# A change to a kernel

A Trainium2 kernel in raw Bass. Each change is traced through the code before it is run; then its result is given, and at the end why.

## The inputs

From the reference program:

~~~python
kernel_name = 'mk_decoder_postln_d1_seqx_r8_e9cbe8'
~~~

The reference program's inputs, by name, type and shape:

~~~text
x: float32 [8, 128, 128]
ctx_1024: float32 [8, 128, 128]
L0_attn_qkv_w: float32 [384, 128]
L0_attn_qkv_b: float32 [384]
L0_attn_proj_w: float32 [128, 128]
L0_attn_proj_b: float32 [128]
L0_attn_rel_emb: float32 [16, 199, 8]
L0_xattn_wq: float32 [128, 128]
L0_xattn_wk: float32 [128, 128]
L0_xattn_wv: float32 [128, 128]
L0_xattn_wo: float32 [128, 128]
L0_ffn_router_w: float32 [64, 128]
L0_ffn_correction_bias: float32 [64]
L0_ffn_up_w: float32 [64, 128, 64]
L0_ffn_down_w: float32 [64, 64, 128]
L0_ffn_shared_up_w: float32 [128, 256]
L0_ffn_shared_down_w: float32 [256, 128]
~~~

## The kernel

This version passes the check below. Parts that the changes do not touch are left out, as marked.

~~~python
from contextlib import ExitStack
import concourse.bass as bass
from concourse import mybir
F32 = mybir.dt.float32
BF16 = mybir.dt.bfloat16
F16 = mybir.dt.float16
F32R = mybir.dt.float32r
ALU = mybir.AluOpType
ACT = mybir.ActivationFunctionType
AX = mybir.AxisListType
NB, L, D = 8, 128, 128
H, HD = 16, 8
NG, GH = 4, 4
MAX_REL = 100
NREL = 2 * MAX_REL - 1
REL0 = L - MAX_REL
NEG = 1.0e8
# ... lines 18 to 30 stand in the diff
NU = NB * NG
STAGES = 2 * NU
LT = 2
LV = LT + 1
# ... lines 35 to 53 stand in the diff
         + [f"bias{n}" for n in range(L // 4)]
         + ["kc0", "kc1"])
def by_vector(task):
    if task.startswith("bias"):
        i = 4 * int(task[4:])
        return i < REL0 or i >= MAX_REL
    return task in ("w_self", "rel", "v0", "v1")
def out_count(task, vector):
    return sum(by_vector(t) == vector for t in TASKS[:TASKS.index(task) + 1])
# ... lines 63 to 68 stand in the diff
    v = probs_by_vector(U)
    return v, sum(probs_by_vector(n) == v for n in range(U + 1))
def decoder_layer(nc, x, ctx_in, qkv_w, qkv_b, proj_w, proj_b, rel_emb, wq, wk, wv, wo,
                  router_w, corr, up_w, down_w, sh_up, sh_down, out):
    with ExitStack() as ctx:
        def sb(name, shape, dt=F32):
            return ctx.enter_context(nc.sbuf_tensor(name, shape, dt))
        def sem(name):
            return ctx.enter_context(nc.semaphore(name))
        ps = [ctx.enter_context(nc.psum_tensor(f"bank{n}", [128, 512], F32)) for n in range(8)]
        with ExitStack() as first:
            def sb1(name, shape, dt=F32):
                return first.enter_context(nc.sbuf_tensor(name, shape, dt))
# ... lines 82 to 88 left out
        w_hi = sb("w_hi", [128, 2, E * IM], F32R)
        w_lo = sb("w_lo", [128, 2, E * IM], F32R)
        x2_hi = sb("x2_hi", [128, NB * L], F32R)
        x2_lo = sb("x2_lo", [128, NB * L], F32R)
        sh_hi = sb("sh_hi", [128, 2, NSH * 128], F32R)
        sh_lo = sb("sh_lo", [128, 2, NSH * 128], F32R)
        with ExitStack() as second:
            def sb2(name, shape, dt=F32):
                return second.enter_context(nc.sbuf_tensor(name, shape, dt))
            k_bd = sb2("k_bd", [128, 2, 2, GH, L], F32R)
# ... lines 99 to 118 stand in the diff
        rel_raw = sb("rel_raw", [128, 2, D])
        qkvb_col = sb("qkvb_col", [128, 3])
        kb_col = sb("kb_col", [128, 1])
        vb_row = sb("vb_row", [128, D])
        pb_row = sb("pb_row", [128, D])
        corr_row = sb("corr_row", [128, E])
        shared = sb("shared", [128, 2, NSH * 128])
        w_t = sb("w_t", [128, 4, D])
        wc_t = sb("wc_t", [128, 4, D])
        rw_t = sb("rw_t", [128, E])
        rel_t = sb("rel_t", [128, 2 * L])
        x_t = sb("x_t", [128, NB * L])
        q_t = sb("q_t", [128, NB * L])
        kc_t = sb("kc_t", [128, NB * L])
        v_aug = sb("v_aug", [128, 2, NB, H, NV])
# ... lines 134 to 141 stand in the diff
        o_norm = sb("o_norm", [128, 2, D])
        on_t = sb("on_t", [128, 2, D])
        res = sb("res", [128, 2, D])
# ... lines 145 to 152 left out
        r_exp = sb("r_exp", [128, HB, E])
        r_one = sb("r_one", [128, HB, E])
        score = sb("score", [128, HB, E])
        biased = sb("biased", [128, HB, E])
# ... lines 157 to 162 left out
        masked = sb("masked", [128, HB, E])
        etop = sb("etop", [128, HB, 8])
        erep = sb("erep", [128, HB, E])
        chosen = sb("chosen", [128, HB, E])
        weight = sb("weight", [128, HB, E])
        wsum = sb("wsum", [128, HB])
# ... lines 169 to 177 stand in the diff
        y_mom = sb("y_mom", [128, HB, 2])
        y_ln = sb("y_ln", [128, HB])
        y_rstd = sb("y_rstd", [128, HB])
# ... lines 181 to 186 left out
        consts_made = sem("consts_made")
        pads_made = sem("pads_made")
# ... lines 189 to 193 left out
        lo_ready = sem("lo_ready")
# ... lines 195 to 198 left out
        pv_done = sem("pv_done")
        back_ready = sem("back_ready")
        ont_ready = sem("ont_ready")
        proj_ready = sem("proj_ready")
        xt_ready = sem("xt_ready")
        q_ready = sem("q_ready")
# ... lines 205 to 211 stand in the diff
        heads_split = sem("heads_split")
        qc_split = sem("qc_split")
        bank_zero = sem("bank_zero")
# ... lines 215 to 219 left out
        pt_out_v = sem("pt_out_v")
        on_ready = sem("on_ready")
        mom_ready = sem("mom_ready")
# ... lines 223 to 229 stand in the diff
        ymom_ready = sem("ymom_ready")
        y_done = sem("y_done")
        out_a = sem("out_a")
# ... lines 233 to 236 left out
        ont_out = sem("ont_out")
        rstd_ready = sem("rstd_ready")
        xt_out = sem("xt_out")
# ... lines 240 to 247 stand in the diff
        block = ctx.enter_context(nc.Block())
        def bank_of(task):
            return ps[PREP_BANKS[TASKS.index(task) % len(PREP_BANKS)]]
        def wait_split(eng, n):
            eng.wait_ge(w_split_v, min(n + 1, BY_POOL))
            if n >= BY_POOL:
                eng.wait_ge(w_split_p, n + 1 - BY_POOL)
        @block.sync
        def _(sp):
            sp.dma_start(w_raw[:, 0:3, :], qkv_w.rearrange("(c r) d -> r c d", r=128)).then_inc(ld["w"], 16)
            sp.dma_start(w_raw[:, 3, :], proj_w).then_inc(ld["w2"], 16)
            for f in range(2):
                sp.dma_start(x_tok[:, f * HB:(f + 1) * HB, :],
                             x[f * HB:(f + 1) * HB].rearrange("b i d -> i b d")).then_inc(ld[f"x{f}"], 16)
            sp.dma_start(qkvb_col[:, :], qkv_b.rearrange("(c r) -> r c", r=128),
                         allow_slow_non_contiguous=True).then_inc(ld["qkvb"], 16)
            rel_v = rel_emb.rearrange("h m d -> m h d")
            sp.dma_start(rel_raw[:, 0, :].rearrange("m (h d) -> m h d", h=H), rel_v[0:128]).then_inc(ld["rel"], 16)
            sp.dma_start(rel_raw[0:NREL - 128, 1, :].rearrange("m (h d) -> m h d", h=H),
                         rel_v[128:NREL]).then_inc(ld["rel2"], 16)
            sp.dma_start(ctx_tok[:, :, :], ctx_in.rearrange("b i d -> i b d")).then_inc(ld["ctx"], 16)
            sp.dma_start(vb_row[:, :], qkv_b[2 * D:3 * D].partition_broadcast(128)).then_inc(ld["vb"], 16)
            for n, w in enumerate((wq, wk, wv, wo)):
                sp.dma_start(wc_raw[:, n, :], w).then_inc(ld[f"c{n}"], 16)
            sp.dma_start(pb_row[:, :], proj_b.partition_broadcast(128)).then_inc(ld["pb"], 16)
            sp.dma_start(rw_raw[:, :], router_w).then_inc(ld["rw"], 16)
            sp.dma_start(corr_row[:, :], corr.partition_broadcast(128)).then_inc(ld["corr"], 16)
            sp.dma_start(shared[:, 0, :], sh_up).then_inc(ld["sup"], 16)
            sp.dma_start(shared[:, 1, :].rearrange("p (c d) -> p c d", c=NSH),
                         sh_down.rearrange("(c i) d -> i c d", c=NSH)).then_inc(ld["sdn"], 16)
            for n in range(NB):
                if n == 0:
                    sp.wait_ge(task_done, TASKS.index(f"bias{L // 4 - 1}") + 1)
                if n >= 2:
                    wait_split(sp, n - 2)
                way, cols = piece(n)
                if way == 0:
                    sp.dma_start(incoming[:, n % 2, :].rearrange("p (e i) -> p e i", i=IM),
                                 up_w[cols.start // IM:cols.stop // IM].rearrange("e d i -> d e i"))\
                        .then_inc(ld[f"piece{n % 2}"], 16)
                else:
                    sp.dma_start(incoming[:, n % 2, :].rearrange("p (c d) -> p c d", d=D),
# ... lines 290 to 295 stand in the diff
            sp.wait_ge(stored, 32)
        @block.gpsimd
        def _(pool):
            chain = [0]
            def link(ins):
                chain[0] += 1
                ins.then_inc(pool_chain, 1)
                pool.wait_ge(pool_chain, chain[0])
            link(nc.gpsimd.memset(ident[:, :], 0.0))
            nc.gpsimd.affine_select(out=ident[:, :], in_=ident[:, :], compare_op=ALU.not_equal, fill=1.0,
# ... lines 306 to 312 stand in the diff
            nc.gpsimd.affine_select(out=head_mask[:, :], in_=head_mask[:, :], compare_op=ALU.is_ge, fill=0.0,
                                    base=HD - 1, pattern=[[HD, H]], channel_multiplier=-1).then_inc(masks_made, 1)
            nc.gpsimd.memset(rel_t[:, :], 0.0).then_inc(pads_made, 1)
            nc.gpsimd.memset(v_aug[:, :, :, :, HD:NV], 1.0).then_inc(pads_made, 1)
            link(nc.gpsimd.memset(rel_mask[:, :], 0.0))
            link(nc.gpsimd.affine_select(out=rel_mask[:, :], in_=rel_mask[:, :], compare_op=ALU.is_ge, fill=-NEG,
                                         base=MAX_REL - 1, pattern=[[1, L]], channel_multiplier=-1))
            nc.gpsimd.affine_select(out=rel_mask[:, :], in_=rel_mask[:, :], compare_op=ALU.is_ge, fill=-NEG,
                                    base=MAX_REL - 1, pattern=[[-1, L]], channel_multiplier=1).then_inc(masks_made, 1)
            link(nc.gpsimd.memset(causal[:, :], 0.0))
            nc.gpsimd.affine_select(out=causal[:, :], in_=causal[:, :], compare_op=ALU.is_ge, fill=CAUSAL,
                                    base=0, pattern=[[-1, L]], channel_multiplier=1).then_inc(consts_made, 1)
            nc.gpsimd.memset(eps_col[:, :], EPS).then_inc(consts_made, 1)
            nc.gpsimd.memset(gscore[:, :, 8:16], -3.0e38).then_inc(consts_made, 1)
            nc.gpsimd.memset(glist[:, :, TOPG:8], -3.0e38).then_inc(consts_made, 1)
# ... lines 328 to 330 left out
            pool.wait_ge(task_done, TASKS.index("x1") + 1)
            nc.gpsimd.tensor_tensor(x_tok[:, :, :], x_tok[:, :, :],
                                    pb_row[:, :].unsqueeze(1).broadcast_to([128, NB, D]), ALU.add).then_inc(xb_made, 1)
            for B in range(2 * NB):
                b, r = B % NB, B % 2
                cols = slice(b * L, (b + 1) * L)
                if B >= 2:
                    pool.wait_ge(scores_ready, 4 * (B - 1))
                if B == 0:
                    pool.wait_ge(groups_made, 2)
                    pool.wait_ge(task_done, TASKS.index(f"bias{L * 3 // 16 - 1}") + 1)
                if B in (0, NB):
                    pool.wait_ge(heads_split, 2 if B == 0 else 3)
                for part, keys in enumerate((k_hi if B < NB else kc_hi, k_t if B < NB else kc_t)):
                    nc.gpsimd.tensor_tensor(k_bd[:, part, r], keys[:, cols].unsqueeze(1).broadcast_to([128, GH, L]),
                                            slot_mask[:, :].unsqueeze(2).broadcast_to([128, GH, L]),
                                            ALU.mult).then_inc(qk_ready, 1)
                if B >= NB:
                    pool.wait_ge(qc_split, b + 1)
                for part, queries in enumerate((q_hi, q_t)):
                    nc.gpsimd.tensor_tensor(q_bd[:, part, r], queries[:, cols].unsqueeze(1).broadcast_to([128, NG, L]),
                                            group_mask[:, :].unsqueeze(2).broadcast_to([128, NG, L]),
                                            ALU.mult).then_inc(qk_ready, 1)
                if B >= NB:
# ... lines 355 to 359 left out
                    way, cols = piece(b)
                    pool.wait_ge(ld[f"piece{b % 2}"], 16 * (b // 2 + 1))
                    nc.gpsimd.tensor_copy(w_hi[:, way, cols], incoming[:, b % 2]).then_inc(w_high, 1)
                    if b >= BY_POOL:
# ... lines 364 to 378 stand in the diff
                        cols = slice(b * L, (b + 1) * L)
                        pool.wait_ge(xt_out, NB + b + 1)
                        nc.gpsimd.tensor_tensor(x2_lo[:, cols], x2_t[:, cols], x2_hi[:, cols],
                                                ALU.subtract).then_inc(x2_split, 1)
                if k >= 0:
                    pool.wait_ge(hi_ready, k + 1)
                    if k >= R:
                        pool.wait_ge(down_done, k - R + 1)
                    nc.gpsimd.tensor_tensor(unit_lo[:, k % R], unit[:, k % 3], unit_hi[:, k % R],
                                            ALU.subtract).then_inc(lo_ready, 1)
        @block.tensor
        def _(pe):
            def start(task):
                n = TASKS.index(task)
# ... lines 393 to 396 left out
            def transposes(task, blocks, rows=128):
                start(task)
                for n, src in enumerate(blocks):
                    cols = src.shape[0]
# ... lines 401 to 460 left out
            pe.wait_ge(consts_made, 1)
            pe.wait_ge(pads_made, 4)
            def product(bank, w, act, first, last):
                for n, (a, b) in enumerate(((0, 0), (1, 0), (0, 1))):
                    ins = nc.tensor.matmul(bank, w[a], act[b], start=(first and n == 0), stop=(last and n == 2),
                                           skip_group_check=True)
                return ins
# ... lines 468 to 488 left out
            def wait_probs(U):
                v, n = probs_copied(U)
                pe.wait_ge(pt_out_v if v else pt_out_a, n)
            def transpose_probs(U):
# ... lines 493 to 495 left out
                for h4 in range(GH):
                    last = nc.tensor.transpose(ps[BP][:, h4 * L:(h4 + 1) * L],
                                               probs[:, U % 3, h4 * L:(h4 + 1) * L], ident[:, :])
                last.then_inc(probst_ready, 1)
            def values_of(U):
                B, g = U // NG, U % NG
# ... lines 502 to 504 left out
                for h4 in range(GH):
                    last = nc.tensor.matmul(ps[BO][32 * h4:32 * h4 + NV, g * L:(g + 1) * L],
                                            v_aug[:, B // NB, B % NB, g * GH + h4, :],
                                            probs_t[:, U % 3, h4 * L:(h4 + 1) * L], start=True, stop=True)
                last.then_inc(pv_done, 1)
            def back(B):
# ... lines 511 to 513 left out
                for g in range(NG):
                    last = nc.tensor.transpose(ps[BM][:, g * 128:(g + 1) * 128], o_t[:, B % 2, g * 128:(g + 1) * 128],
                                               ident[:, :])
                last.then_inc(back_ready, 1)
            def turn_outputs(B):
                pe.wait_ge(on_ready, B + 1)
                if B >= 2:
                    pe.wait_ge(xt_out, B - 1)
                if NG * B + M + TURN > CT[0]:
                    pe.wait_ge(ct_out, 1)
                nc.tensor.transpose(ps[BN][:, 0:128], o_norm[:, B % 2, :], ident[:, :]).then_inc(ont_ready, 1)
            def read_tokens(B):
                pe.wait_ge(qc_out, B + 1) if B < NB else pe.wait_ge(logit_exp, B - NB + 1)
            def output_projection(B):
                pe.wait_ge(ont_out, B + 1)
# ... lines 529 to 533 left out
                nc.tensor.matmul(ps[BX][:, 0:D], on_t[:, B % 2, :], w, start=True, stop=True)\
                    .then_inc(proj_ready, 1)
            def turn_tokens(B):
                pe.wait_ge(x_norm, B + 1)
                src = (x1_tok if B < NB else x2_tok)[:, B % NB, :]
                pe.wait_ge(ont_out, min(B + 2, 2 * NB))
                if NG * B + M + TOKENS > CT[0]:
                    pe.wait_ge(ct_out, 1)
                nc.tensor.transpose(ps[BN][:, 0:D], src, ident[:, :]).then_inc(xt_ready, 1)
            def use_tokens(B):
                b = B % NB
                pe.wait_ge(xt_out, B + 1)
                pe.wait_ge(mom_ready, min(B + 2, 2 * NB))
                if B == 2 * NB - 1:
                    read_tokens(B - 1)
                if B < NB:
                    nc.tensor.matmul(ps[BX][:, 0:L], wc_t[:, 0, :], x1_t[:, b % 2, :], start=True, stop=True)\
                        .then_inc(q_ready, 1)
                else:
# ... lines 553 to 593 stand in the diff
                if k == 0:
                    pe.wait_ge(ot_out, 2 * NB)
                if k == CH:
                    pe.wait_ge(ct_out, 2)
                if c >= 0:
                    w = [t[:, 1, c * 128:(c + 1) * 128] for t in (w_hi, w_lo)]
                else:
                    w = [t[:, 1, (c + NSH) * 128:(c + NSH + 1) * 128] for t in (sh_hi, sh_lo)]
                product(ps[(BO, BN)[f]][:, :], w, (unit_hi[:, k % R], unit_lo[:, k % R]), c == -NSH,
                        c == NPAIR - 1).then_inc(down_done, 1)
            def turn_y(f):
# ... lines 605 to 609 left out
                for n in range(HB):
                    last = nc.tensor.transpose(ps[BM][:, n * D:(n + 1) * D], y_t[:, n * L:(n + 1) * L], ident[:, :])
                last.then_inc(yback_ready, 1)
            for s in range(STEPS):
                k = s - MOE0
                if s < STAGES:
                    scores(s)
                if 0 <= k < 2 * CH:
# ... lines 618 to 625 stand in the diff
                        part((s - m) // NG)
                if 0 <= s - LT < STAGES:
                    transpose_probs(s - LT)
                if 0 <= s - LV < STAGES:
                    values_of(s - LV)
                if k == CH + LD + 2:
# ... lines 632 to 636 left out
        def _(act):
            chain = [0]
            def link(ins):
                chain[0] += 1
                ins.then_inc(a_chain, 1)
                act.wait_ge(a_chain, chain[0])
            act.preload_act_table_set("natural_log_exp_and_others")
            def done(task):
                act.wait_ge(task_done, TASKS.index(task) + 1)
                return bank_of(task)[:, :]
            nc.scalar.copy(x_t[:, 0:HT], done("x0")).then_inc(out_a, 1)
            nc.scalar.copy(x_t[:, HT:], done("x1")).then_inc(out_a, 1)
            act.wait_ge(ld["qkvb"], 16)
            nc.scalar.activation(q_t[:, 0:HT], done("q0"), ACT.Identity, bias=qkvb_col[:, 0:1]).then_inc(out_a, 1)
            nc.scalar.activation(q_t[:, HT:], done("q1"), ACT.Identity, bias=qkvb_col[:, 0:1]).then_inc(out_a, 1)
            link(nc.scalar.mul(kb_col[:, :], qkvb_col[:, 1:2], SCALE))
            for f in range(2):
                nc.scalar.activation(k_t[:, f * HT:(f + 1) * HT], done(f"k{f}"), ACT.Identity, bias=kb_col[:, :],
                                     scale=SCALE).then_inc(out_a, 1)
            nc.scalar.copy(wc_t[:, :, :].rearrange("p c d -> p (c d)"), done("w_cross")).then_inc(out_a, 1)
            nc.scalar.copy(ctx_t[:, 0:HT], done("ctx0")).then_inc(out_a, 1)
            nc.scalar.copy(ctx_t[:, HT:], done("ctx1")).then_inc(out_a, 1)
# ... lines 659 to 661 left out
            nc.scalar.copy(rw_t[:, :], done("w_router")[:, 0:E]).then_inc(out_a, 1)
            for n in range(L // 4):
                if not by_vector(f"bias{n}"):
                    nc.scalar.copy(pos[:, :, 4 * n:4 * n + 4],
                                   done(f"bias{n}").rearrange("p (i r) -> p r i", i=4)).then_inc(out_a, 1)
            nc.scalar.mul(kc_t[:, 0:HT], done("kc0"), SCALE).then_inc(out_a, 1)
            nc.scalar.mul(kc_t[:, HT:], done("kc1"), SCALE).then_inc(out_a, 1)
            act.wait_ge(consts_made, 4)
            def exps(U):
# ... lines 671 to 673 left out
                for h4 in range(GH):
                    last = nc.scalar.activation(probs[:, U % 3, h4 * L:(h4 + 1) * L],
                                                ps[BS[U % 3]][:, h4 * L:(h4 + 1) * L], ACT.Exp,
                                                bias=neg_max[:, U % 4, h4:h4 + 1])
                last.then_inc(exp_done, 1)
            def probs_out(U):
                act.wait_ge(probst_ready, U + 1)
                if U >= 3:
                    act.wait_ge(pv_done, U - 2)
                nc.scalar.copy(probs_t[:, U % 3, :], ps[BP][:, :]).then_inc(pt_out_a, 1)
            def outputs_out(B):
                act.wait_ge(pv_done, NG * (B + 1))
                if B >= 2:
                    act.wait_ge(back_ready, B - 1)
                nc.scalar.copy(o_t[:, B % 2, :], ps[BO][:, :]).then_inc(ot_out, 1)
            def turned_out(B):
# ... lines 690 to 692 left out
                nc.scalar.copy(on_t[:, B % 2, :], ps[BN][:, 0:128]).then_inc(ont_out, 1)
            def deviation(B):
                act.wait_ge(mom_ready, B + 1)
                link(nc.scalar.activation(ln_var[:, B % 2], moments[:, B % 2, 1:2], ACT.Ln, bias=eps_col[:, :]))
                nc.scalar.activation(rstd[:, B % 2], ln_var[:, B % 2], ACT.Exp, scale=-0.5).then_inc(rstd_ready, 1)
            def tokens_out(B):
# ... lines 699 to 705 left out
                if B >= NB:
                    nc.scalar.copy(x2_hi[:, b * L:(b + 1) * L], ps[BN][:, 0:D])
                nc.scalar.copy(dst, ps[BN][:, 0:D]).then_inc(xt_out, 1)
            def queries_out(B):
                b = B % NB
                if B < NB:
                    act.wait_ge(q_ready, b + 1)
                    act.wait_ge(qk_ready, 4 * (b + 1))
                    nc.scalar.activation(q_hi[:, b * L:(b + 1) * L].bitcast(F32R), ps[BX][:, 0:L], ACT.Identity)
                    nc.scalar.copy(qc_t[:, b * L:(b + 1) * L], ps[BX][:, 0:L]).then_inc(qc_out, 1)
                else:
                    act.wait_ge(logit_ready, b + 1)
                    if b in (HB, HB + 2):
                        act.wait_ge(exp_read, (b - HB) // 2 + 1)
                    nc.scalar.activation(r_exp[:, b % HB, :], ps[BX][:, 0:E], ACT.Exp, scale=-1.0)\
# ... lines 721 to 738 stand in the diff
                    act.wait_ge(yback_ready, 1)
                nc.scalar.copy(y_t[:, :], ps[(BO, BN)[f]][:, :]).then_inc(y_out_t, 1)
            def y_deviation(f):
                act.wait_ge(ymom_ready, f + 1)
                link(nc.scalar.activation(y_ln[:, :], y_mom[:, :, 1], ACT.Ln, bias=eps_col[:, :]))
                nc.scalar.activation(y_rstd[:, :], y_ln[:, :], ACT.Exp, scale=-0.5).then_inc(yrstd_ready, 1)
            for s in range(STEPS):
                k = s - MOE0
                for m, part in ((M - 1, outputs_out), (M + TURN + 1, turned_out), (M + TOKENS + 1, tokens_out),
# ... lines 748 to 753 stand in the diff
                    probs_out(s - LT)
                if s < STAGES:
                    exps(s)
                if 0 <= k < 2 * CH:
                    squares(k)
                if (s - M - PROJ - 1) % NG == 0 and 0 <= (s - M - PROJ - 1) // NG < 2 * NB:
                    deviation((s - M - PROJ - 1) // NG)
                if k == CH + LD:
                    y_copy(0)
                if k == CH + LD + 5:
# ... lines 764 to 767 left out
        def _(dve):
            chain = [0]
            def link(ins):
                chain[0] += 1
                ins.then_inc(v_chain, 1)
                dve.wait_ge(v_chain, chain[0])
            def mark(ins):
                chain[0] += 1
                ins.then_inc(v_chain, 1)
# ... lines 777 to 779 left out
            def done(task):
                dve.wait_ge(task_done, TASKS.index(task) + 1)
                return bank_of(task)[:, :]
            nc.vector.memset(ps[BO][:, :], 0.0).then_inc(bank_zero, 1)
            dve.wait_ge(masks_made, 1)
            nc.vector.tensor_reduce(slot_mask[:, :], head_mask[:, :].rearrange("p (g h) -> p h g", g=NG),
                                    AX.X, ALU.add).then_inc(groups_made, 1)
            nc.vector.tensor_reduce(group_mask[:, :], head_mask[:, :].rearrange("p (g h) -> p g h", g=NG),
                                    AX.X, ALU.add).then_inc(groups_made, 1)
            nc.vector.tensor_copy(w_t[:, :, :].rearrange("p c d -> p (c d)"), done("w_self")).then_inc(out_v, 1)
            dve.wait_ge(pads_made, 3)
            nc.vector.tensor_copy(rel_t[:, REL0:REL0 + NREL], done("rel")[:, 0:NREL]).then_inc(out_v, 1)
            def spread_queries(c):
                if c >= 2:
                    dve.wait_ge(task_done, TASKS.index(f"bias{8 * (c - 1) - 1}") + 1)
# ... lines 795 to 802 left out
            def values_out(half):
                nc.vector.tensor_tensor(v_aug[:, 0, half * HB:(half + 1) * HB, :, 0:HD],
                                        done(f"v{half}").rearrange("p (b h d) -> p b h d", b=HB, h=H),
                                        vb_row[:, :].rearrange("p (h d) -> p h d", h=H).unsqueeze(1)
                                        .broadcast_to([128, HB, H, HD]), ALU.add).then_inc(out_v, 1)
            def bias_out(n):
                nc.vector.tensor_tensor(pos[:, :, 4 * n:4 * n + 4], done(f"bias{n}").rearrange("p (i r) -> p r i", i=4),
                                        rel_mask[:, 4 * n:4 * n + 4].unsqueeze(1).broadcast_to([128, H * NB, 4]),
                                        ALU.add).then_inc(out_v, 1)
# ... lines 812 to 818 left out
            for n in range(L // 4):
# ... lines 820 to 823 left out
                if n == 10:
                    dve.wait_ge(out_a, out_count("k1", False))
                    split_heads(k_hi, k_t, slice(0, NB * L)).then_inc(heads_split, 1)
                if n == 17:
                    dve.wait_ge(spread_ready, 4)
                    split_heads(q_hi, q_t, slice(0, NB * L)).then_inc(heads_split, 1)
# ... lines 830 to 837 left out
            def probs_out(U):
                dve.wait_ge(probst_ready, U + 1)
                if U >= 3:
                    dve.wait_ge(pv_done, U - 2)
                nc.vector.tensor_copy(probs_t[:, U % 3, :], ps[BP][:, :]).then_inc(pt_out_v, 1)
# ... lines 843 to 851 left out
            def residual(B):
# ... lines 853 to 855 left out
                base = (x_tok if B < NB else x1_tok)[:, B % NB, :]
# ... lines 857 to 859 left out
            def layer_norm(B):
                dve.wait_ge(rstd_ready, B + 1)
                dst = (x1_tok if B < NB else x2_tok)[:, B % NB, :]
                nc.vector.tensor_scalar(dst, res[:, B % 2, :], moments[:, B % 2, 0:1], rstd[:, B % 2, :],
                                        ALU.subtract, ALU.mult).then_inc(x_norm, 1)
            def route(q, part):
                seqs = BATCHES[q][0]
                size, first = len(seqs), seqs[0] % HB
                all_n = slice(first, first + size)
                settle()
                if part == 0:
                    dve.wait_ge(logit_exp, seqs[-1] + 1)
# ... lines 872 to 897 left out
                if part == 8:
                    link(nc.vector.tensor_tensor(gkeep[:, all_n, :], grep[:, all_n, 0:EG],
                                                 gscore[:, all_n, 0:EG], ALU.not_equal))
                    mark(nc.vector.tensor_tensor(
                        masked[:, all_n, :].rearrange("p n (g e) -> p (n g) e", g=EG),
                        biased[:, all_n, :].rearrange("p n (g e) -> p (n g) e", g=EG),
                        gkeep[:, all_n, :].rearrange("p n g -> p (n g)").unsqueeze(2)
                        .broadcast_to([128, size * EG, ES]),
                        ALU.mult))
                if part == 9:
                    for n in range(first, first + size):
                        last = nc.vector.max(etop[:, n, :], masked[:, n, :])
                    mark(last)
                if part == 10:
                    for n in range(first, first + size):
                        last = nc.vector.match_replace(erep[:, n, :], etop[:, n, :], masked[:, n, :], 3.0e38)
                    link(last)
                    mark(nc.vector.tensor_tensor(chosen[:, all_n, :], erep[:, all_n, :], masked[:, all_n, :],
                                                 ALU.not_equal))
                if part == 11:
                    link(nc.vector.tensor_tensor(weight[:, all_n, :], score[:, all_n, :], chosen[:, all_n, :],
                                                 ALU.mult))
                    link(nc.vector.tensor_reduce(wsum[:, all_n], weight[:, all_n, :], AX.X, ALU.add))
                    link(nc.vector.tensor_scalar(wsum1[:, all_n], wsum[:, all_n], 1e-20, None, ALU.add))
# ... lines 922 to 938 stand in the diff
                    dve.wait_ge(shared_high, 1)
                    nc.vector.tensor_tensor(sh_lo[:, :, :], shared[:, :, :], sh_hi[:, :, :], ALU.subtract)
                way, cols = piece(n)
                nc.vector.tensor_tensor(w_lo[:, way, cols], incoming[:, n % 2], w_hi[:, way, cols],
# ... lines 943 to 963 stand in the diff
                        last = nc.vector.bn_stats(y_stats[:, n, :], y_res[:, n, :])
                    link(last)
                    for n in range(HB):
# ... lines 967 to 972 left out
                link(nc.vector.tensor_tensor(y_res[:, :, :].rearrange("p n d -> p (n d)"), ps[BM][:, :],
                                             x2_tok[:, f * HB:(f + 1) * HB, :].rearrange("p n d -> p (n d)"), ALU.add))
            def y_norm(f):
                dve.wait_ge(yrstd_ready, f + 1)
                for n in range(HB):
                    last = nc.vector.tensor_scalar(y_out[:, f * HB + n, :], y_res[:, n, :], y_mom[:, n, 0:1],
                                                   y_rstd[:, n:n + 1], ALU.subtract, ALU.mult)
                last.then_inc(y_done, 1)
            for s in range(STEPS):
                k = s - MOE0
                for m, part in ((M + BACK + 1, normalise), (M + PROJ + 1, residual), (M + NORM, layer_norm)):
                    if (s - m) % NG == 0 and 0 <= (s - m) // NG < 2 * NB:
                        part((s - m) // NG)
                if s < STAGES:
                    maxima(s)
                if 0 <= s - LT < STAGES and probs_by_vector(s - LT):
# ... lines 989 to 997 stand in the diff
                if (s - M - USE - 3) % NG == 0 and 0 <= (s - M - USE - 3) // NG < NB:
                    b = (s - M - USE - 3) // NG
                    dve.wait_ge(qc_out, b + 1)
                    nc.vector.tensor_tensor(q_t[:, b * L:(b + 1) * L], q_t[:, b * L:(b + 1) * L],
                                            q_hi[:, b * L:(b + 1) * L], ALU.subtract).then_inc(qc_split, 1)
                if (s - NG * NB - 2) % NG == 0 and 0 <= (s - NG * NB - 2) // NG < BY_POOL:
                    split_weights((s - NG * NB - 2) // NG)
                if k == CH + LD + 3:
                    y_residual(0, 0)
                if k == CH + LD + 4:
# ... lines 1008 to 1015 stand in the diff
_INS = ["x", "ctx_1024", "L0_attn_qkv_w", "L0_attn_qkv_b", "L0_attn_proj_w", "L0_attn_proj_b", "L0_attn_rel_emb",
        "L0_xattn_wq", "L0_xattn_wk", "L0_xattn_wv", "L0_xattn_wo", "L0_ffn_router_w", "L0_ffn_correction_bias",
        "L0_ffn_up_w", "L0_ffn_down_w", "L0_ffn_shared_up_w", "L0_ffn_shared_down_w"]
def kernel(**inputs):
# ... lines 1020 to 1025 left out
    for name in _INS:
        a = _np.ascontiguousarray(inputs[name])
        arrays[f"in_{name}"] = a
        args.append(nc.dram_tensor(f"in_{name}", a.shape, _mybir.dt.from_np(a.dtype), kind="ExternalInput").ap())
    args.append(nc.dram_tensor("out_0", (NB, L, D), F32, kind="ExternalOutput").ap())
# ... lines 1031 to 1033 left out
~~~

## The check

Each version is built for the chip and then run in the instruction-level simulator with its race detector on. The run must end, and the outputs must be finite and agree with the reference within bounds. A version can fail by a data race, a semaphore race, a deadlock, NaN or inf, wrong values, a read of memory that it has not written, or a refusal by the build. The simulator fills memory that was never written with NaN and refuses most reads of bytes that still belong to an earlier tile.

## Change 1, to the kernel above

~~~diff
--- before.py
+++ after.py
@@ -18,13 +18,13 @@
 CAUSAL = -1.0e30
 SCALE = float(HD) ** -0.5
 EPS = 1e-5
+TINY = 1e-18
 E, TOPK, EG, TOPG = 64, 8, 8, 4
 ES = E // EG
 IM = 64
 NPAIR = E // 2
 NSH = 2
 ROUTE_SCALE = 2.5
-LO = 4096.0
 HB = 4
 HT = HB * L
 NV = HD + 1
@@ -35,19 +35,24 @@
 M = LV + NG + 1
 MOE0 = STAGES + LV
 CH = NPAIR + NSH
+ROOTS, ROOT_RING = 2, 5
+ROOT_SETS = NPAIR // ROOTS
 LD = 4
 STEPS = MOE0 + 2 * CH + LD
 R = LD + 1
 PARTS = 14
 BACK, TURN, PROJ, TOKENS, USE = 0, 2, 4, 8, 10
 NORM = 7
-BATCHES = [(range(0, 2), 2), (range(2, 4), 3.5), (range(4, 8), 0.875)]
+BATCHES = [(range(0, 2), 2), (range(2, 4), 3.5), (range(4, 8), 1.2)]
 ROUTE0 = [NG * (NB + seqs[-1]) + M + USE + 2 for seqs, _ in BATCHES]
-CT = [ROUTE0[1] + 5, ROUTE0[2] + 17]
+def part_step(q, part):
+    return ROUTE0[q] + int(min(part, PARTS - 2) / BATCHES[q][1]) + (part == PARTS - 1)
+ROOTS_AT = [part_step(q, PARTS - 1) for q in range(len(BATCHES))]
+CT = [ROOTS_AT[1], ROOTS_AT[2] + 1]
 BY_POOL = 6
 REST2 = 2 * NB
 BS, BX, BP, BO, BM, BN = (1, 4, 0), 2, 3, 5, 6, 7
-BH, BC = (0, 1), (3, 4)
+BH = (0, 1, 3, 4)
 PREP_BANKS = [0, 1, 2, 3, 4, 6, 7]
 TASKS = (["w_self", "x0", "x1", "q0", "q1", "rel", "k0", "k1", "v0", "v1", "w_cross", "ctx0", "ctx1",
           "vc0", "vc1", "w_router"]
@@ -63,6 +68,9 @@
 def piece(n):
     size = 2 * E * IM // NB
     return n // (NB // 2), slice(n % (NB // 2) * size, (n % (NB // 2) + 1) * size)
+def units_before(sets):
+    f, m = sets // ROOT_SETS, sets % ROOT_SETS
+    return f * CH + (NSH + m * ROOTS if m else 0)
 def probs_by_vector(U):
     return U % (2 if U < NU else 4) == 0
 def probs_copied(U):
@@ -99,20 +107,20 @@
             q_bd = sb2("q_bd", [128, 2, 2, NG, L], F32R)
             kc_hi = sb2("kc_hi", [128, NB * L])
             incoming = sb2("incoming", [128, 2, 2 * E * IM // NB])
-        relu_sb = sb("relu_sb", [128, HT])
-        sq = sb("sq", [128, 2, HT])
+            probs = sb2("probs", [128, 3, 512])
+            probs_t = sb2("probs_t", [128, 3, 512])
+        roots = sb("roots", [128, ROOT_RING, ROOTS, HT])
+        scaled = sb("scaled", [128, 3, HT])
         unit = sb("unit", [128, 3, HT])
         unit_hi = sb("unit_hi", [128, R, HT], F32R)
         unit_lo = sb("unit_lo", [128, R, HT], F32R)
         ident = sb("ident", [128, 128])
         identb = sb("identb", [128, 128], BF16)
-        ident_h = sb("ident_h", [128, 128], F16)
         head_mask = sb("head_mask", [128, H])
         slot_mask = sb("slot_mask", [128, GH])
         group_mask = sb("group_mask", [128, NG])
         rel_mask = sb("rel_mask", [128, L])
         causal = sb("causal", [128, L], BF16)
-        select = sb("select", [128, NPAIR, 2, IM], F16)
         x_tok = sb("x_tok", [128, NB, D])
         ctx_tok = sb("ctx_tok", [128, NB, D])
         rw_raw = sb("rw_raw", [E, D])
@@ -134,8 +142,6 @@
         k_hi = sb("k_hi", [128, NB * L])
         q_hi = sb("q_hi", [128, NB * L])
         qc_t = q_t
-        probs = sb("probs", [128, 3, 512])
-        probs_t = sb("probs_t", [128, 3, 512])
         neg_max = sb("neg_max", [128, 4, GH])
         o_t = sb("o_t", [128, 2, 512])
         rden = sb("rden", [128, 2, H])
@@ -169,9 +175,11 @@
         wsum1 = sb("wsum1", [128, HB])
         wrec = sb("wrec", [128, HB])
         comb = sb("comb", [128, HB, E])
-        comb_rest = sb("comb_rest", [128, HB, E])
-        comb_split = sb("comb_split", [128, HB, 2, E], F16)
-        comb_t = sb("comb_t", [128, NB * L], F16)
+        comb_ln, root0, root_inv, root_sum = r_one, biased, erep, masked
+        root = sb("root", [128, HB, E])
+        root_t = sb("root_t", [E, NB * L])
+        tiny_col = sb("tiny_col", [128, 1])
+        root_dram = nc.dram_tensor("root_dram", (E, NB * L), F32, kind="Internal").ap()
         y_t = sb("y_t", [128, HT])
         y_res = sb("y_res", [128, HB, D])
         y_stats = sb("y_stats", [128, HB, 6])
@@ -205,7 +213,8 @@
         logit_ready = sem("logit_ready")
         ct_ready = sem("ct_ready")
         h_ready = sem("h_ready")
-        c_ready = sem("c_ready")
+        roots_kept = sem("roots_kept")
+        roots_here = [sem(f"roots_here{n}") for n in range(ROOT_RING)]
         down_done = sem("down_done")
         y_ready = sem("y_ready")
         yback_ready = sem("yback_ready")
@@ -223,7 +232,8 @@
         x_norm = sem("x_norm")
         exp_read = sem("exp_read")
         comb_ready = sem("comb_ready")
-        unit_ready = sem("unit_ready")
+        root_ready = sem("root_ready")
+        root_newton = sem("root_newton")
         hi_ready = sem("hi_ready")
         w_split_v = sem("w_split_v")
         x2_split = sem("x2_split")
@@ -240,8 +250,7 @@
         qc_out = sem("qc_out")
         logit_exp = sem("logit_exp")
         ct_out = sem("ct_out")
-        relu_ready = sem("relu_ready")
-        sq_ready = sem("sq_ready")
+        scaled_ready = sem("scaled_ready")
         y_out_t = sem("y_out_t")
         yrstd_ready = sem("yrstd_ready")
         stored = sem("stored")
@@ -290,6 +299,22 @@
                                  down_w.rearrange("(c e) i d -> (e i) c d", e=2)[:, cols.start // D:cols.stop // D])\
                         .then_inc(ld[f"piece{n % 2}"], 16)
             for f in range(2):
+                cols = slice(f * HT, (f + 1) * HT)
+                sp.wait_ge(ct_out, f + 1)
+                if f == 0:
+                    wait_split(sp, NB - 1)
+                    sp.wait_ge(pv_done, STAGES)
+                sp.dma_start(root_dram[:, cols], root_t[:, cols]).then_inc(roots_kept, 16)
+                sp.wait_ge(roots_kept, 16 * (f + 1))
+                for m in range(ROOT_SETS):
+                    n = f * ROOT_SETS + m
+                    if n >= ROOT_RING:
+                        sp.wait_ge(scaled_ready, units_before(n - ROOT_RING + 1))
+                    some = root_dram[2 * ROOTS * m:2 * ROOTS * (m + 1), cols].rearrange("(c e) t -> e c t", e=2)
+                    for e in range(2):
+                        sp.dma_start(roots[e * IM:(e + 1) * IM, n % ROOT_RING], some[e].partition_broadcast(IM))\
+                            .then_inc(roots_here[n % ROOT_RING], 16)
+            for f in range(2):
                 sp.wait_ge(y_done, f + 1)
                 sp.dma_start(out[f * HB:(f + 1) * HB].rearrange("b i d -> i b d"),
                              y_out[:, f * HB:(f + 1) * HB, :]).then_inc(stored, 16)
@@ -306,7 +331,7 @@
                                     base=0, pattern=[[-1, 128]], channel_multiplier=1).then_inc(ident_made, 1)
             pool.wait_ge(ident_made, 1)
             nc.gpsimd.tensor_copy(identb[:, :], ident[:, :]).then_inc(pads_made, 1)
-            nc.gpsimd.tensor_copy(ident_h[:, :], ident[:, :]).then_inc(pads_made, 1)
+            nc.gpsimd.memset(tiny_col[:, :], TINY).then_inc(pads_made, 1)
             link(nc.gpsimd.memset(head_mask[:, :], 1.0))
             link(nc.gpsimd.affine_select(out=head_mask[:, :], in_=head_mask[:, :], compare_op=ALU.is_ge, fill=0.0,
                                          base=0, pattern=[[-HD, H]], channel_multiplier=1))
@@ -364,15 +389,6 @@
                         pool.wait_ge(w_high, b + 1)
                         nc.gpsimd.tensor_tensor(w_lo[:, way, cols], incoming[:, b % 2], w_hi[:, way, cols],
                                                 ALU.subtract).then_inc(w_split_p, 1)
-                if B < NB:
-                    n = NPAIR // NB
-                    some, at = select[:, B * n:(B + 1) * n], -2 * B * n
-                    link(nc.gpsimd.memset(some, 0.0))
-                    link(nc.gpsimd.affine_select(out=some, in_=some, compare_op=ALU.not_equal, fill=1.0, base=at,
-                                                 pattern=[[-2, n], [-1, 2], [0, IM]], channel_multiplier=1))
-                    nc.gpsimd.affine_select(out=some, in_=some, compare_op=ALU.not_equal, fill=1.0 / LO,
-                                            base=at - E, pattern=[[-2, n], [-1, 2], [0, IM]],
-                                            channel_multiplier=1).then_inc(consts_made, 1)
             for k in range(-1, 2 * CH):
                 if k in (-1, REST2):
                     for b in range(0 if k < 0 else HB, HB if k < 0 else NB):
@@ -553,41 +569,28 @@
                     nc.tensor.matmul(ps[BX][:, 0:E], x2_t[:, b * L:(b + 1) * L], rw_t[:, :],
                                      start=True, stop=True).then_inc(logit_ready, 1)
             def turn_weights(f):
-                pe.wait_ge(comb_ready, f + 2)
+                pe.wait_ge(root_ready, f + 2)
                 pe.wait_ge(ont_out, min((CT[f] - M - TURN) // NG + 1, 2 * NB))
                 pe.wait_ge(xt_out, min((CT[f] - M - TOKENS) // NG + 1, 2 * NB))
                 for n in range(HB):
-                    last = nc.tensor.transpose(ps[BN][:, n * 64:(n + 1) * 64].bitcast(F16),
-                                               comb_split[:, n, :, :].rearrange("p s e -> p (s e)"), ident_h[:, :])
+                    last = nc.tensor.transpose(ps[BN][0:E, n * L:(n + 1) * L], root[:, n, :], ident[:, :])
                 last.then_inc(ct_ready, 1)
             def expert_up(k):
                 f, c = k // CH, k % CH - NSH
-                if k >= 2:
-                    pe.wait_ge(relu_ready, k - 1)
+                if k >= len(BH):
+                    pe.wait_ge(scaled_ready, k - len(BH) + 1)
                 if c == -NSH:
                     pe.wait_ge(x2_split, (f + 1) * HB)
                 if k == 0:
                     wait_split(pe, NB - 1)
                     pe.wait_ge(exp_done, STAGES)
+                    wait_probs(STAGES - 1)
                 if c >= 0:
                     w = [t[:, 0, c * 128:(c + 1) * 128] for t in (w_hi, w_lo)]
                 else:
                     w = [t[:, 0, (c + NSH) * 128:(c + NSH + 1) * 128] for t in (sh_hi, sh_lo)]
-                product(ps[BH[k % 2]][:, :], w, [t[:, f * HT:(f + 1) * HT] for t in (x2_hi, x2_lo)],
+                product(ps[BH[k % len(BH)]][:, :], w, [t[:, f * HT:(f + 1) * HT] for t in (x2_hi, x2_lo)],
                         True, True).then_inc(h_ready, 1)
-            def spread_weights(k):
-                f, c = k // CH, k % CH - NSH
-                if c >= 0:
-                    n = f * NPAIR + c
-                    if n >= 2:
-                        pe.wait_ge(unit_ready, k - 1 if c >= 2 else k - 1 - NSH)
-                    if c == 0:
-                        pe.wait_ge(ct_out, f + 1)
-                    if n == 0:
-                        wait_probs(STAGES - 1)
-                        pe.wait_ge(consts_made, 4 + NB)
-                    nc.tensor.matmul(ps[BC[n % 2]][:, :], select[:, c].rearrange("p e i -> p (e i)"),
-                                     comb_t[:, f * HT:(f + 1) * HT], start=True, stop=True).then_inc(c_ready, 1)
             def expert_down(k):
                 f, c = k // CH, k % CH - NSH
                 pe.wait_ge(lo_ready, k + 1)
@@ -618,8 +621,6 @@
                     expert_up(k)
                 if s in CT:
                     turn_weights(CT.index(s))
-                if 0 <= k < 2 * CH:
-                    spread_weights(k)
                 for m, part in ((M + BACK, back), (M + TURN, turn_outputs), (M + PROJ, output_projection),
                                 (M + TOKENS, turn_tokens), (M + USE, use_tokens)):
                     if (s - m) % NG == 0 and 0 <= (s - m) // NG < 2 * NB:
@@ -721,18 +722,21 @@
                         .then_inc(logit_exp, 1)
             def weights_out(f):
                 act.wait_ge(ct_ready, f + 1)
-                nc.scalar.copy(comb_t[:, f * HT:(f + 1) * HT], ps[BN][:, 0:HT // 2].bitcast(F16)).then_inc(ct_out, 1)
+                nc.scalar.copy(root_t[:, f * HT:(f + 1) * HT], ps[BN][0:E, :]).then_inc(ct_out, 1)
+            def first_roots(q):
+                seqs = BATCHES[q][0]
+                at = slice(seqs[0] % HB, seqs[0] % HB + len(seqs))
+                act.wait_ge(comb_ready, q + 1)
+                link(nc.scalar.activation(comb_ln[:, at, :], comb[:, at, :], ACT.Ln, bias=tiny_col[:, :]))
+                nc.scalar.activation(root0[:, at, :], comb_ln[:, at, :], ACT.Exp, scale=0.5).then_inc(root_newton, 1)
             def squares(k):
-                act.wait_ge(h_ready, k + 1)
-                if k == 0:
-                    wait_split(act, NB - 1)
-                else:
-                    act.wait_ge(sq_ready, k)
-                nc.scalar.activation(relu_sb[:, :], ps[BH[k % 2]][:, :], ACT.Relu).then_inc(relu_ready, 1)
-                if k >= 2:
-                    act.wait_ge(unit_ready, k - 1)
-                act.wait_ge(relu_ready, k + 1)
-                nc.scalar.activation(sq[:, k % 2], relu_sb[:, :], ACT.Square).then_inc(sq_ready, 1)
+                act.wait_ge(scaled_ready, k + 1)
+                if k >= 3:
+                    act.wait_ge(lo_ready, k - 2)
+                if k >= R:
+                    act.wait_ge(down_done, k - R + 1)
+                nc.scalar.activation(unit[:, k % 3], scaled[:, k % 3], ACT.Square)
+                nc.scalar.activation(unit_hi[:, k % R], scaled[:, k % 3], ACT.Square).then_inc(hi_ready, 1)
             def y_copy(f):
                 act.wait_ge(down_done, (f + 1) * CH)
                 if f == 1:
@@ -748,6 +752,8 @@
                                 (M + USE + 1, queries_out)):
                     if (s - m) % NG == 0 and 0 <= (s - m) // NG < 2 * NB:
                         part((s - m) // NG)
+                if s in ROOTS_AT:
+                    first_roots(ROOTS_AT.index(s))
                 if s in CT:
                     weights_out(CT.index(s))
                 if 0 <= s - LT < STAGES and not probs_by_vector(s - LT):
@@ -922,17 +928,22 @@
                     mark(nc.vector.reciprocal(wrec[:, all_n], wsum1[:, all_n]))
                 if part == 12:
                     if q >= 2:
-                        dve.wait_ge(ct_ready, 1)
+                        dve.wait_ge(root_newton, q)
                     for n in range(first, first + size):
                         last = nc.vector.tensor_scalar(comb[:, n, :], weight[:, n, :], wrec[:, n:n + 1], ROUTE_SCALE,
                                                        ALU.mult, ALU.mult)
-                    mark(last)
+                    last.then_inc(comb_ready, 1)
                 if part == 13:
-                    link(nc.vector.tensor_copy(comb_split[:, all_n, 0, :], comb[:, all_n, :]))
-                    link(nc.vector.tensor_tensor(comb_rest[:, all_n, :], comb[:, all_n, :], comb_split[:, all_n, 0, :],
-                                                 ALU.subtract))
-                    nc.vector.tensor_scalar(comb_split[:, all_n, 1, :], comb_rest[:, all_n, :], LO, None, ALU.mult)\
-                        .then_inc(comb_ready, 1)
+                    dve.wait_ge(root_newton, q + 1)
+                    link(nc.vector.reciprocal(root_inv[:, all_n, :], root0[:, all_n, :]))
+                    link(nc.vector.tensor_tensor(root_sum[:, all_n, :], comb[:, all_n, :], root_inv[:, all_n, :],
+                                                 ALU.mult))
+                    link(nc.vector.tensor_tensor(root_inv[:, all_n, :], root_sum[:, all_n, :], root0[:, all_n, :],
+                                                 ALU.add))
+                    if q >= 2:
+                        dve.wait_ge(ct_ready, 1)
+                    nc.vector.scalar_tensor_tensor(root[:, all_n, :], root_inv[:, all_n, :], 0.5, chosen[:, all_n, :],
+                                                   ALU.mult, ALU.mult).then_inc(root_ready, 1)
             def split_weights(n):
                 dve.wait_ge(w_high, n + 1)
                 if n == 0:
@@ -943,21 +954,18 @@
                                         ALU.subtract).then_inc(w_split_v, 1)
             def units(k):
                 f, c = k // CH, k % CH - NSH
-                dve.wait_ge(sq_ready, k + 1)
+                dve.wait_ge(h_ready, k + 1)
                 if k >= 3:
-                    dve.wait_ge(lo_ready, k - 2)
+                    dve.wait_ge(hi_ready, k - 2)
+                h = ps[BH[k % len(BH)]][:, :]
                 if c >= 0:
-                    n = f * NPAIR + c
-                    dve.wait_ge(c_ready, n + 1)
-                    ins = nc.vector.tensor_tensor(unit[:, k % 3], ps[BC[n % 2]][:, :], sq[:, k % 2], ALU.mult)
+                    n = f * ROOT_SETS + c // ROOTS
+                    dve.wait_ge(roots_here[n % ROOT_RING], 32 * (n // ROOT_RING + 1))
+                    ins = nc.vector.scalar_tensor_tensor(scaled[:, k % 3], h, 0.0, roots[:, n % ROOT_RING, c % ROOTS],
+                                                         ALU.max, ALU.mult)
                 else:
-                    ins = nc.vector.tensor_copy(unit[:, k % 3], sq[:, k % 2])
-                ins.then_inc(unit_ready, 1)
-            def units_high(k):
-                dve.wait_ge(unit_ready, k + 1)
-                if k >= R:
-                    dve.wait_ge(down_done, k - R + 1)
-                nc.vector.tensor_copy(unit_hi[:, k % R], unit[:, k % 3]).then_inc(hi_ready, 1)
+                    ins = nc.vector.tensor_scalar(scaled[:, k % 3], h, 0.0, None, ALU.max)
+                ins.then_inc(scaled_ready, 1)
             def y_residual(f, part):
                 if part == 1:
                     for n in range(HB):
@@ -989,9 +997,9 @@
                     probs_out(s - LT)
                 if 0 <= k < 2 * CH:
                     units(k)
-                for q, (_, rate) in enumerate(BATCHES):
+                for q in range(len(BATCHES)):
                     for part in range(PARTS):
-                        if s - ROUTE0[q] == int(part / rate):
+                        if s == part_step(q, part):
                             route(q, part)
                 if s == 2:
                     split_heads(kc_hi, kc_t, slice(0, NB * L)).then_inc(heads_split, 1)
@@ -1008,8 +1016,6 @@
                     y_residual(0, 1)
                 if k == CH + LD + 6:
                     y_norm(0)
-                if 0 <= k < 2 * CH:
-                    units_high(k)
             y_residual(1, 0)
             y_residual(1, 1)
             y_norm(1)
~~~

### Trace

1. The hunks in order.
 - Constants: `TINY` is added and `LO` dropped. `ROOTS, ROOT_RING = 2, 5` and `ROOT_SETS = 16` are new. The last rate in `BATCHES` is 1.2. `part_step` and `ROOTS_AT` are new, `CT` is recomputed, and `BH` becomes banks 0, 1, 3, 4.
 - `units_before` is added.
 - Allocation: `probs` and `probs_t` move into `second`. `roots` and `scaled` replace `relu_sb` and `sq`. `ident_h`, `select`, `comb_rest`, `comb_split` and `comb_t` go. `root`, `root_t`, `tiny_col`, `root_dram` and four aliases come.
 - Semaphores: `c_ready`, `unit_ready`, `relu_ready` and `sq_ready` go. `roots_kept`, five `roots_here`, `root_ready`, `root_newton` and `scaled_ready` come.
 - SP: stores `root_t` to DRAM and broadcasts it back in 32 sets.
 - Pool: `tiny_col` replaces `ident_h`, and the `select` block goes.
 - PE: `turn_weights` transposes `root` into `ps[BN][0:E]`, `expert_up` uses four banks, and `spread_weights` goes.
 - ACT: `weights_out`, `first_roots` and `squares`.
 - DVE: route parts 12 and 13, `units`, and no `units_high`.

2. Step numbers. `LV` = 3, so `M` = 3+4+1 = 8. `NU` = 32, `STAGES` = 64, `MOE0` = 67, `CH` = 34, `STEPS` = 67+68+4 = 139. `ROUTE0` = 4*(8+1)+20 = 56, 4*(8+3)+20 = 64, 4*(8+7)+20 = 80. Part 12 falls at 56+6 = 62, 64+int(3.43) = 67, 80+10 = 90. Part 13 is one later: `ROOTS_AT` = [63, 68, 91]. `CT` = [68, 92]. Before the change `CT` was [69, 97].

3. Space and overlays. Removed after `second`: 2048+4096+256+8192+12288+1024+1024+2048 = 30976 B. Added: 20480+6144+1024+4096+4 = 31748 B. Growth is under 1 KiB. The full total needs lines that are left out. `second` now holds 8192+8192+4096+8192+6144+6144 = 40960 B, and `roots` (20480) lies over `k_bd`, `q_bd` and `kc_hi`. Could the first roots DMA land while PE still reads `k_bd`? SP waits `pv_done, STAGES` first, which follows every score. `scaled` lies over `incoming`; its first write follows `h_ready` 1, and `expert_up(0)` runs `wait_split(pe, NB - 1)`. `unit_hi` covers `probs_t`. ACT runs `outputs_out(15)` at step 7+60 = 67 with `pv_done` 64, and in that step it comes before `squares(0)`. These overlays are ordered.

4. The roots ring. Each set gives 2 DMAs of 16, and DVE waits for 32*(n//5+1). Set 5 reuses slot 0 after `scaled_ready` >= `units_before(1)` = 4, that is two shared units and units 2 and 3, the readers of set 0. Set 15 waits `units_before(11)` = 24. Set 20 waits `units_before(16)` = 34. Set 31 waits `units_before(27)` = 34+2+22 = 58. Could a partial count of the next pair satisfy a wait? The next pair is issued only after DVE has passed the full 32. The Trainium skill warns about DMAs that share one semaphore; here every wait is for the full total of all issued. Closed. The DRAM reload waits `roots_kept` 16*(f+1), which is also a full count.

5. Operands. `scalar_tensor_tensor` in `units` has one PSUM input and one SBUF input, which stays within the skill's PSUM limit of one tensor input. The transposes write fp32 [64, 128] blocks, four filling one 2 KiB bank. `squares` reads SBUF and writes `unit` and `unit_hi` at fp32 width. `tiny_col` is written before `pads_made`. PE waits `pads_made, 4`, and ACT's `Ln` follows `comb_ready`, reached after much PE work. No refusal appears here.

6. The root handshake. DVE at step 67 runs part 12 of q = 1, which brings `comb_ready` to 2. At 68 ACT's `first_roots(1)` gives `root_newton` 2, and DVE's part 13 gives `root_ready` 2. DVE's `units(1)` precedes it and needs `h_ready` 2, from PE `expert_up(1)`, which precedes `turn_weights` in step 68. Since k = 1 is below 4 there is no `scaled_ready` wait. This part of the chain makes progress.

7. `turn_weights(0)` at PE step 68. Its waits are:
 - `pe.wait_ge(root_ready, f + 2)`: 2, supplied as in step 6.
 - `ont_out` >= min((68-8-2)//4+1, 16) = 14+1 = 15. `turn_outputs(14)` is at PE step 10+56 = 66 and `turned_out(14)` at ACT step 67. Supplied.
 - `xt_out` >= min((68-8-8)//4+1, 16) = 52//4+1 = 14.
 Who gives the fourteenth `xt_out`? `tokens_out(B)` increments it once per B, so B = 13 is needed. That call stands at ACT step `M + TOKENS + 1` + 52 = 69 and copies `ps[BN][:, 0:D]`, produced by `turn_tokens(13)` on PE at step 16+52 = 68.

8. Does PE issue `turn_tokens(13)` before `turn_weights(0)` within step 68? The loop body reads `if s in CT:` / `turn_weights(CT.index(s))`, then `for m, part in ((M + BACK, back), ... (M + TOKENS, turn_tokens), ...)`. So `turn_weights(0)` comes first, and PE blocks on a count that depends on its own next instructions. With the old value 69 the formula gave 53//4+1 = 14 too, but `turn_tokens(13)` had been issued in step 68 and ACT ran `tokens_out(13)` ahead of `weights_out(0)` in step 69.

9. Could another increment supply it? The other printed uses agree with one increment per B: `pe.wait_ge(xt_out, B + 1)` in `use_tokens` and Pool's `NB + b + 1`. ACT closes a second loop by itself: at step 68 `weights_out(0)` waits `ct_ready` 1, from the blocked `turn_weights(0)`, while `tokens_out(13)` stands at its step 69. Even if some unseen line of `tokens_out` differed, its call comes later in ACT's stream.

10. The second turn. At 92 the clamps apply: `xt_out` min(76//4+1, 16) = 16, where `turn_tokens(15)` is at 76. That one is sound. It is never reached.

11. Weighing. Ring counts, overlays and the root handshake hold. The fault is `CT[0]` = 68, which falls on the very step of `turn_tokens(13)`. PE waits for `xt_out` 14 before issuing the transpose that leads to it, on every schedule. DVE, Pool and SP then starve behind it. No earlier race was found on the printed lines. The forecast is a deadlock.

Verdict before the run: it deadlocks (chance of passing: 3 in 100).

### Result

The version deadlocked.

~~~text
DeadlockException: Deadlock detected!
simulate(): machine quiescent with 26 timeline(s) still parked — deadlock:
  core 0 I-2232: parked on SemWait { wait: SyncWait { sync_type: semaphore, id: 180, ant_name: Some("xt_out"), wait_mode: sem_ge_imm, wait_value: Some(14), wait_reg: None }, receive_overhead_ns: 29 }
  core 0 I-354: parked on SemWait { wait: SyncWait { sync_type: semaphore, id: 168, ant_name: Some("hi_ready"), wait_mode: sem_ge_imm, wait_value: Some(2), wait_reg: None }, receive_overhead_ns: 35 }
  core 0 I-3640: parked on SemWait { wait: SyncWait { sync_type: semaphore, id: 141, ant_name: Some("ct_ready"), wait_mode: sem_ge_imm, wait_value: Some(1), wait_reg: None }, receive_overhead_ns: 8 }
[cut]
~~~

## Trying a fix

Steps 7 and 8 found this: the message's `xt_out` wait with `wait_value: Some(14)` is `turn_weights(0)` at `CT[0]` = 68, ahead of `turn_tokens(13)`. The `ct_ready` wait for 1 is `weights_out(0)`. The line `CT = [ROOTS_AT[1], ...` must give 69; the list is cut.

~~~diff
--- before.py
+++ after.py
@@ -49,5 +49,5 @@
     return ROUTE0[q] + int(min(part, PARTS - 2) / BATCHES[q][1]) + (part == PARTS - 1)
 ROOTS_AT = [part_step(q, PARTS - 1) for q in range(len(BATCHES))]
-CT = [ROOTS_AT[1], ROOTS_AT[2] + 1]
+CT = [ROOTS_AT[1] + 1, ROOTS_AT[2] + 1]
 BY_POOL = 6
 REST2 = 2 * NB
~~~

At 69 PE has issued `turn_tokens(13)`, and ACT runs `tokens_out(13)` before `weights_out(0)`, so fourteen is reached. `turn_outputs(15)` at 70 still waits for `ct_out`. DVE supplies `root_ready` 2 at 68, before `units(2)` waits for the roots. Space is unchanged. The remaining risk is a race or a wrong value in the new roots path that the deadlock hid, perhaps through a left-out line; a pass is more likely. Chance of passing: 80 in 100.

The patched version passed the check.

The run confirms that moving the first turn to step 69 removes the deadlock and that the roots path then passes; the patched version was not run on a chip. The patch cures the fault and gives up the one step by which the change had brought the first turn forward, from 69 to 68; the second turn keeps its move from 97 to 92. The cause's "must give 69" is too strong: by the printed code the count in `turn_weights` could be lowered to 13 instead, if the strict comparison in `turn_tokens` also took in step 68.

## Why change 1 failed

An engine cannot pass a wait whose increment depends on a later instruction of its own. The rule follows from the in-order streams in the code. Before the change the first turn stood one step after `turn_tokens(13)`, so PE had already issued the transpose that the wait counted. A chip would hang as well; the Trainium skill's hang page lists unsatisfiable semaphore waits as a usual cause.

The trace in hindsight. The forecast of a deadlock was right, and steps 7 and 8, which decide it, hold; the message also bears out the second wait that step 9 gave to ACT. Step 3 rests on an assumed allocation order, and it leaves `unit` over the tail of `incoming` and part of `probs` unexamined. Its space total needed left-out lines. The failing run stops before the roots ring is used; the patched version's pass supports steps 3 to 5 in the simulator only.

To carry over. When a change moves a step constant that also feeds wait counts and strict comparisons, recompute each count at the new step and check, by the order of calls inside that step, that the same engine has already issued what the counted increment depends on.
